# A change to a kernel

A Trainium2 kernel in raw Bass for eight cores. Each change is traced through the code before it is run; then its result is given, and at the end why.

## The inputs

The reference program's inputs, by name, type and shape, before any split over the cores:

~~~text
L0_attn_x: float32 [4, 4096, 1024]
L0_attn_Wqkv_w: float32 [3072, 1024]
L0_attn_Wqkv_b: float32 [3072]
L0_attn_out_w: float32 [1024, 1024]
L0_attn_out_b: float32 [1024]
L0_ffn_wqkv: float32 [2, 1024, 1536]
L0_ffn_q_scale: float32 [2, 64]
L0_ffn_k_scale: float32 [2, 64]
L0_ffn_wo: float32 [2, 512, 1024]
L0_ffn_ln_g: float32 [2, 1024]
L0_ffn_ln_b: float32 [2, 1024]
L0_ffn_w1: float32 [2, 1024, 5460]
L0_ffn_b1: float32 [2, 5460]
L0_ffn_w2: float32 [2, 2730, 1024]
L0_ffn_b2: float32 [2, 1024]
L1_attn_Wq: float32 [1024, 1024]
L1_attn_Wk: float32 [1024, 1024]
L1_attn_Wv: float32 [1024, 1024]
L1_ffn_weight: float32 [1024, 1024]
L1_ffn_gate_w: float32 [8, 1024]
L1_ffn_lora_U: float32 [8, 16, 1024]
L1_ffn_lora_V: float32 [8, 1024, 16]
~~~

## The kernel

This version passes the check below. Parts that the changes do not touch are left out, as marked.

~~~python
import contextlib
import numpy as np
import concourse.bass as bass
import concourse.mybir as mybir
from concourse.bass_utils import run_bass_kernel_spmd
F32 = mybir.dt.float32
BF16 = mybir.dt.bfloat16
AF = mybir.ActivationFunctionType
# ... lines 9 to 18 stand in the diff
XWN = 5
# ... lines 20 to 25 left out
    def up(self, event, by=1):
        self.count += by
        self.values[(self.name, event)] = self.count
        return self.sem, by
    def up16(self, event):
        return self.up(event, 16)
    def at(self, event):
        return self.sem, self.values.get((self.name, event), 1)
    def now(self):
        return self.sem, self.count
# ... lines 36 to 39 left out
    def wait_ge(self, sem, value):
        if self.met.get(sem.name, 0) < value:
            self.met[sem.name] = value
            self.engine.wait_ge(sem, value)
def chunks4(lo, hi, w=4):
    return [list(range(j, min(hi, j + w))) for j in range(lo, hi, w)]
# ... lines 46 to 59 left out
class Program:
    def __init__(self, nc, ctx, values):
        self.nc = nc
        E = ctx.enter_context
        def din(name, shape, dt=F32):
            return nc.dram_tensor(name, shape, dt, kind="ExternalInput").ap()
        def dint(name, shape, dt=F32):
            return nc.dram_tensor(name, shape, dt, kind="Internal").ap()
# ... lines 68 to 71 left out
        self.xin = din("xin", [NTOK, D])
# ... lines 73 to 77 left out
        self.mask_sp_d = din("mask_sp", [4, TIL, 640])
        self.tab4_d = din("tab4", [NT, TIL, 256])
# ... lines 80 to 98 left out
        self.w_qkvT_d = din("w_l0a_qkvT", [D, 3 * D])
# ... lines 100 to 106 stand in the diff
        self.z_d = dint("z_d", [NTOK, D])
        self.x2_d = dint("x2_d", [NTOK, D])
        self.w1_st = dint("w1_st", [2, D, 5460], BF16)
        self.w2_st = dint("w2_st", [2, 2730, D], BF16)
        self.XW = sb("XW", [TIL, XWN, D], F32)
        SMB = sb("SMB", [TIL, NTOK + 4 * D], BF16)
        self.frow_b = SMB[0:1, 0:NTOK]
        self.biasq_b = SMB[0:1, NTOK:NTOK + 3 * D]
        self.biaso_b = SMB[0:1, NTOK + 3 * D:NTOK + 4 * D]
# ... lines 116 to 134 left out
        a_tile = self.a_tile = sb("a_tile", [TIL, 4, D], BF16)
# ... lines 136 to 144 left out
        self.mask_base = sb("mask_base_s", [TIL, 640], BF16)
        self.maskcur = sb("maskcur", [TIL, 640], BF16)
# ... lines 147 to 165 left out
        self.tb_raw = PTA[:, 4096:6144].bitcast(F32).rearrange("p (a b) -> p a b", b=256)
# ... lines 167 to 189 left out
        self.S = {n: Sig(E(nc.semaphore(n)), n, values) for n in SIGNALS}
# ... lines 191 to 198 left out
def key_runs(j):
    runs = []
    off = 0
    for t in range(j - 4, j + 1):
# ... lines 203 to 205 left out
        else:
# ... lines 207 to 223 stand in the diff
        for a in range(8):
            for part in range(6):
                s = slice(part * 910, (part + 1) * 910)
                buf = p.w1g_buf[:, len(out) % 2, :, :].rearrange("p a b -> p (a b)")[:, 0:910]
                r = slice(a * TIL, (a + 1) * TIL)
                out.append((p.w_ffn_w1_d[l, r, s], buf, p.w1_st[l, r, s]))
        for a in range(22):
            w = 42 if a == 21 else TIL
            buf = p.w1g_buf[:, len(out) % 2, :, :].rearrange("p a b -> p (a b)")[0:w, 0:1024]
# ... lines 233 to 235 left out
def pool_program(p, e):
    S, w = p.S, Waiter(e)
# ... lines 238 to 247 left out
        e.dma_start(out=p.woT_res[:, a, :], in_=p.w_outT_d[r, :]).then_inc(*S["wres_in"].up16(("A", "o", a)))
# ... lines 249 to 258 stand in the diff
            if n < len(pieces):
                src, buf, _ = pieces[n]
                if n >= 2:
                    w.wait_ge(*S["stage_out%d" % (n % 2)].at(n - 2))
                e.dma_start(out=buf, in_=src).then_inc(*S["stage_in%d" % (n % 2)].up16(n))
                n += 1
    stage_end(p, w, e, 1)
    for l in range(2):
# ... lines 267 to 271 left out
        for c in range(4):
            for nh in range(2):
                e.dma_start(out=p.wo_rhs(c, nh),
                            in_=p.w_ffn_wo_d[l, c * TIL:(c + 1) * TIL, nh * 512:(nh + 1) * 512]
# ... lines 276 to 285 stand in the diff
        e.dma_start(out=p.bet_cur[:], in_=p.bet_d[l]).then_inc(*S["scale_in"].up16(("bet", l)))
# ... lines 287 to 293 left out
    e.dma_start(out=p.mask_base[:, 0:256], in_=p.m1_base_d).then_inc(*S["cast_in"].up16("m1"))
    e.dma_start(out=p.maskcur[:, 0:256], in_=p.m1_sp_d).then_inc(*S["mask_in"].up16("m1"))
    for b in range(len(E_BLOCKS)):
        for ni in range(16):
            ring = ni % 2
            wd = p.w_l1q_d if ni < 8 else p.w_l1k_d
            if b or ni >= 2:
                w.wait_ge(*S["projected"].at(("E", b, ni - 2) if ni >= 2 else ("E", b - 1, 14 + ni)))
# ... lines 302 to 315 left out
def sync_program(p, e):
    S, w = p.S, Waiter(e)
    e.dma_start(out=p.fpart[:], in_=p.fpart_d).then_inc(*S["const_in"].up16("fpart"))
# ... lines 319 to 325 stand in the diff
                    ).then_inc(*S["x_in%d" % (j % XWN)].up16((tag, j)))
    def store_x(j, dst, tag, ready):
        w.wait_ge(*ready)
        e.dma_start(out=dst[j * TIL:(j + 1) * TIL, :], in_=p.XW[:, j % XWN, :]
                    ).then_inc(*S["x_out%d" % (j % XWN)].up16((tag, j)))
    loaded = set()
    pieces = staging(p)
    n = 0
# ... lines 334 to 349 stand in the diff
    w.wait_ge(*S["stage_out1"].now())
# ... lines 351 to 381 stand in the diff
        w.wait_ge(*S["y_out"].now())
# ... lines 383 to 386 left out
        out_d = p.xl2_d if l == 0 else p.z_d
        q_lo = Q_LO[l]
        blocks = ffn_blocks(l)
        for bi, tiles in enumerate(blocks):
            for ii, j in enumerate(tiles):
# ... lines 392 to 396 left out
                e.dma_start(out=p.XW[:, j % XWN, :], in_=p.y_d[j * TIL:(j + 1) * TIL, :]
                            ).then_inc(*S["x_in%d" % (j % XWN)].up16(("C", l, j)))
# ... lines 399 to 443 left out
        stage_end(p, w, e, 3 + 2 * l)
# ... lines 445 to 457 stand in the diff
    for k in range(XWN):
# ... lines 459 to 485 stand in the diff
    for k in range(XWN):
        w.wait_ge(*S["x_out%d" % k].now())
def pe_transposes(p, e, src, n):
    for c in range(n):
        out = p.PS_T[:, c * TIL:(c + 1) * TIL]
        last = e.transpose(out, src(c), p.identb[:])
    return last
def pe_program(p, e):
    S, w = p.S, Waiter(e)
# ... lines 495 to 498 left out
    for b, tiles in enumerate(A_BLOCKS):
        nb = len(tiles)
        cols = nb * TIL
        ring = b % 2
        lo = tiles[0] * TIL
        for ii, j in enumerate(tiles):
            w.wait_ge(*S["dve"].at(("A", b, ii, "norm")))
# ... lines 506 to 523 stand in the diff
                         start=(d == 0), stop=False)
            e.matmul(p.quad[k][:, 0:cols], p.biasq_b[:, ni * TIL:(ni + 1) * TIL], p.frow_b[:, lo:lo + cols],
                     start=False, stop=True).then_inc(*S["projected"].up(("A", b, ni)))
        if b == 0:
            w.wait_ge(*S["wres_in"].at(("A", "o", 7)))
        for ii, j in enumerate(tiles):
            for nh in range(2):
# ... lines 531 to 535 left out
                else:
                    w.wait_ge(*S["act_evicted"].at(("A", b, "v", g - 4)))
# ... lines 538 to 544 left out
        for ii, j in enumerate(tiles):
# ... lines 546 to 549 left out
        w.wait_ge(*S["dve"].at(("A", b, nb - 1, "ktok")))
        w.wait_ge(*S["dve"].at(("A", b, "v", 2 * nb - 2)))
        w.wait_ge(*S["act_evicted"].at(("A", b, "v", 2 * nb - 1)))
        def outputs(ii, j):
            w.wait_ge(*S["act_evicted"].at(("A", j, "o", 1)))
            if ii:
                w.wait_ge(*S["dve"].at(("A", j - 1, "oT")))
            pe_transposes(p, e, lambda c: p.o_tok[:, c * TIL:(c + 1) * TIL], 8
                          ).then_inc(*S["xposed"].up(("A", j, "o")))
            w.wait_ge(*S["dve"].at(("A", j, "oT")))
            if ii:
                w.wait_ge(*S["dve"].at(("A", j - 1, "ynorm")))
            for nh in range(2):
                for c in range(8):
                    e.matmul(p.PS_MM[:, nh, :], p.oT_t[:, c, :], p.woT_res[:, c, nh * 512:(nh + 1) * 512],
                             start=(c == 0), stop=False)
                e.matmul(p.PS_MM[:, nh, :], p.frow_b[:, j * TIL:(j + 1) * TIL],
                         p.biaso_b[:, nh * 512:(nh + 1) * 512], start=False, stop=True
# ... lines 568 to 574 stand in the diff
                    w.wait_ge(*S["dve"].at(("A", j - 1, "masked", g + 2)))
# ... lines 576 to 579 left out
                                  start=True, stop=True)
# ... lines 581 to 591 stand in the diff
                    e.matmul(out, p.sT_m[:, hh, :], p.v_blk[:, ii, h * 64:(h + 1) * 64], start=True, stop=False)
                    mm = e.matmul(out, p.qT_blk[o:o + 64, q, sl], p.state_sb[o:o + 64, q * 64:(q + 1) * 64],
                                  start=False, stop=True)
# ... lines 595 to 608 stand in the diff
        stage_end(p, w, e, 2 + 2 * l)
# ... lines 610 to 615 left out
def pe_ffn_attn(p, e, w, l):
    S = p.S
    q_lo = Q_LO[l]
    blocks = ffn_attn_blocks(l)
    kv_lo = blocks[0][0]
    def prep(j, free):
        w.wait_ge(*S["act_evicted"].at(("B", l, j, "h")))
        if free:
# ... lines 624 to 637 stand in the diff
            if ii == 0 and bi:
# ... lines 639 to 641 left out
            for part in range(3):
                if g >= 4:
                    bg = g - 4
                    sig = S["act_evicted"] if bg % 3 == 1 else S["dve"]
                    w.wait_ge(*sig.at(("B", l, tiles[bg // 3], bg % 3)))
# ... lines 647 to 650 left out
                mm.then_inc(*S["projected"].up(("B", l, j, part)))
                g += 1
        for ii, j in enumerate(tiles):
            w.wait_ge(*S["dve"].at(("B", l, bi, "qfb")))
            w.wait_ge(*S["dve"].at(prev))
# ... lines 656 to 661 left out
            prev = ("B", l, j, "kT")
# ... lines 663 to 665 left out
        for ii, j in enumerate(tiles):
# ... lines 667 to 684 left out
            for h in range(8):
# ... lines 686 to 691 left out
                prev = ("B", l, j, "PT", h)
# ... lines 693 to 703 left out
            prev = ("B", l, j, "oT")
# ... lines 705 to 711 left out
    S = p.S
    w.wait_ge(*S["scale_in"].at(("b2", l)))
    for bi, tiles in enumerate(ffn_blocks(l)):
        nb = len(tiles)
        cols = nb * TIL
        for ii, j in enumerate(tiles):
# ... lines 718 to 756 left out
def pe_l1_attn(p, e, w):
    S = p.S
    prev = None
    w.wait_ge(*S["wres_in"].at(("E", 7)))
    for b, tiles in enumerate(E_BLOCKS):
        nb = len(tiles)
        cols = nb * TIL
        ring = b % 2
        for ii, j in enumerate(tiles):
# ... lines 766 to 770 left out
            prev = ("E", j, "xhT")
        w.wait_ge(*S["dve"].at(prev))
        for ni in range(16):
# ... lines 774 to 776 left out
            elif ni >= 2:
                w.wait_ge(*S["act_evicted"].at(("E", b, "q", ni - 2)))
# ... lines 779 to 783 left out
            mm.then_inc(*S["projected"].up(("E", b, ni)))
        for ii, j in enumerate(tiles):
            for nh in range(2):
# ... lines 787 to 790 left out
                mm.then_inc(*S["projected"].up(("E", j, "v", nh)))
        w.wait_ge(*S["dve"].at(("E", tiles[-1], "v", 1)))
# ... lines 793 to 806 stand in the diff
# ... lines 807 to 813 left out
            for h in range(16):
# ... lines 815 to 817 left out
                w.wait_ge(*S["dve"].at(prev))
                pe_transposes(p, e, lambda c: p.Pm[:, c * TIL:(c + 1) * TIL], 2
# ... lines 820 to 826 stand in the diff
# ... lines 827 to 830 left out
                mm.then_inc(*S["attended"].up(("E", j, h)))
def pe_l1_ffn(p, e, w):
# ... lines 833 to 839 stand in the diff
        pe_transposes(p, e, lambda c: p.o_tok[:, c * TIL:(c + 1) * TIL], 8
                      ).then_inc(*S["xposed"].up(("F", j, "h")))
        w.wait_ge(*S["dve"].at(("F", j, "oT")))
# ... lines 843 to 845 left out
# ... lines 846 to 852 stand in the diff
# ... lines 853 to 856 left out
        prev = ("F", j, "loraT")
        w.wait_ge(*S["dve"].at(prev))
# ... lines 859 to 861 left out
def act_squares(p, e, w, src, col, ready, event):
    S = p.S
    w.wait_ge(*ready)
    w.wait_ge(*S["act_stat"].now())
    e.activation(p.junk[:, 0:src.shape[-1]], src, AF.Square, bias=0.0, scale=1.0,
                 accum_out=p.stat[:, col:col + 1]).then_inc(*S["act_stat"].up(event))
def act_sqrt(p, e, w, sl, event):
    S = p.S
    w.wait_ge(*S["dve"].at(event + ("var",)))
    e.activation(p.stat2[:, sl], p.stat[:, sl], AF.Sqrt, bias=0.0, scale=1.0
                 ).then_inc(*S["act_stat"].up(event + ("std",)))
def act_copy(p, e, out, src, scale=1.0):
    return e.activation(out, src, AF.Identity, bias=0.0, scale=scale)
def act_program(p, e):
    S, w = p.S, Waiter(e)
    w.wait_ge(*S["dve"].at("init"))
    for b, tiles in enumerate(A_BLOCKS):
# ... lines 879 to 889 stand in the diff
        for g in range(1, 2 * nb, 2):
            w.wait_ge(*S["projected"].at(("A", b, "v", g)))
            act_copy(p, e, p.v_blk[:, g // 2, 512:1024], p.quad[g % 4]
                     ).then_inc(*S["act_evicted"].up(("A", b, "v", g)))
        def evict_o(ii, j):
            for bank in range(2):
                w.wait_ge(*S["attended"].at(("A", j, 2 * bank + 1)))
                if ii:
                    w.wait_ge(*S["xposed"].at(("A", j - 1, "o")))
                act_copy(p, e, p.o_tok[:, bank * 512:(bank + 1) * 512], p.PS_O[:, bank, :]
                         ).then_inc(*S["act_evicted"].up(("A", j, "o", bank)))
        def norm_o(j):
            w.wait_ge(*S["act_stat"].now())
            for nh in range(2):
                w.wait_ge(*S["outproj"].at(("A", j, nh)))
# ... lines 905 to 915 stand in the diff
# ... lines 916 to 918 left out
    for b, tiles in enumerate(D_BLOCKS):
        for ii, j in enumerate(tiles):
            act_squares(p, e, w, p.A2W[:, j % 4, :], ii, S["a2_in%d" % (j % 4)].at(("D", j)), ("D", b, "sq", ii))
        act_sqrt(p, e, w, slice(0, len(tiles)), ("D", b))
# ... lines 923 to 927 left out
def act_ffn_attn(p, e, w, l):
    S = p.S
    q_lo = Q_LO[l]
    blocks = ffn_attn_blocks(l)
    kv_lo = blocks[0][0]
    def prep(j):
        if l == 0:
            act_squares(p, e, w, p.XW[:, j % XWN, :], 0, S["x_in%d" % (j % XWN)].at(("B", l, j)), ("B", l, j, "sq"))
            act_sqrt(p, e, w, slice(0, 1), ("B", l, j))
# ... lines 937 to 946 stand in the diff
            prep(j)
            w.wait_ge(*S["projected"].at(("B", l, j, 1)))
            if bi:
                w.wait_ge(*S["dve"].at(("B", l, bi - 1, "kfb")))
            act_copy(p, e, p.kraw[:, ii, :], p.quad[(ii * 3 + 1) % 4]).then_inc(*S["act_evicted"].up(("B", l, j, 1)))
        for side in range(2):
# ... lines 953 to 956 left out
            else:
                w.wait_ge(*S["act_evicted"].at(("B", l, tiles[-1], 1)))
                w.wait_ge(*S["dve"].at(("B", l, bi, "qfb")))
            w.wait_ge(*S["act_stat"].now())
            e.activation(p.junk2v[:, 0:nb, :], raw[:, 0:nb, :], AF.Square, bias=0.0, scale=1.0
                         ).then_inc(*S["act_stat"].up(("B", l, bi, "sq", side)))
# ... lines 963 to 965 left out
        for ii, j in enumerate(tiles):
# ... lines 967 to 982 left out
def act_ffn(p, e, w, l):
    S = p.S
    w.wait_ge(*S["const_in"].at(("b1g", l)))
    for bi, tiles in enumerate(ffn_blocks(l)):
        nb = len(tiles)
# ... lines 988 to 990 left out
        for ii, j in enumerate(tiles):
            act_squares(p, e, w, p.A2W[:, ii, :], ii, S["a2_in%d" % ii].at(("C", l, j)), ("C", l, bi, "sq", ii))
        act_sqrt(p, e, w, slice(0, nb), ("C", l, bi))
        for cc in range(22):
            wd = 42 if cc == 21 else TIL
            w.wait_ge(*S["projected"].at(("C", l, bi, cc)))
# ... lines 997 to 1002 left out
def act_l1_attn(p, e, w):
    S = p.S
    for b, tiles in enumerate(E_BLOCKS):
        nb = len(tiles)
        cols = nb * TIL
        for ii, j in enumerate(tiles):
            if b and ii == 0:
                w.wait_ge(*S["dve"].at(("E", j - 1, "x3")))
            act_squares(p, e, w, p.XW[:, j % XWN, :], ii, S["x_in%d" % (j % XWN)].at(("E", j)), ("E", b, "sq", ii))
# ... lines 1012 to 1018 stand in the diff
            w.wait_ge(*S["projected"].at(("E", b, ni)))
# ... lines 1020 to 1027 stand in the diff
                    w.wait_ge(*S["xposed"].at(("E", j, "P", h - 1)))
# ... lines 1029 to 1031 left out
            w.wait_ge(*S["attended"].at(("E", j, 15)))
            w.wait_ge(*S["dve"].at(("E", j, "inv", 15)))
            for h in range(16):
                act_copy(p, e, p.ynorm[:, h * 64:(h + 1) * 64], p.PS_O[:, h // 8, (h % 8) * 64:(h % 8 + 1) * 64],
                         p.stati[:, 40 + h:41 + h]).then_inc(*S["act_evicted"].up(("E", j, "o", h)))
# ... lines 1037 to 1039 left out
    S = p.S
    for b, tiles in enumerate(F_BLOCKS):
        if b:
            w.wait_ge(*S["dve"].at(("F", tiles[0] - 1, "x4")))
        for ii, j in enumerate(tiles):
            act_squares(p, e, w, p.XW[:, j % XWN, :], ii, S["x_in%d" % (j % XWN)].at(("F", j)), ("F", b, "sq", ii))
        act_sqrt(p, e, w, slice(0, len(tiles)), ("F", b))
        for ii, j in enumerate(tiles):
# ... lines 1048 to 1061 left out
    V = p.S["dve"]
# ... lines 1063 to 1075 left out
    V = p.S["dve"]
    e.reduce_sum(p.stat2[:, col:col + 1].unsqueeze(2), src.unsqueeze(1), axis=AX.X).then_inc(*V.up(None))
def dve_two_halves(p, e, w, squares, event):
    V = p.S["dve"]
# ... lines 1080 to 1090 left out
def dve_spread(p, e, dst, event, n=8):
    V = p.S["dve"]
# ... lines 1093 to 1096 left out
def dve_program(p, e):
    S, w = p.S, Waiter(e)
    V = S["dve"]
# ... lines 1100 to 1106 left out
    for b, tiles in enumerate(A_BLOCKS):
        nb = len(tiles)
        cols = nb * TIL
        ring = b % 2
        for ii, j in enumerate(tiles):
# ... lines 1112 to 1115 left out
        for ii, j in enumerate(tiles):
            e.tensor_scalar(p.a_tile[:, ii, :], p.XW[:, j % XWN, :], p.statm[:, ii:ii + 1], p.stati[:, ii:ii + 1],
                            op0=ALU.subtract, op1=ALU.mult).then_inc(*V.up(("A", b, ii, "norm")))
        for ii, j in enumerate(tiles):
            w.wait_ge(*S["xposed"].at(("A", b, ii, "x")))
            dve_spread(p, e, lambda h: p.xhT[:, ring, 4 * h:4 * h + 4, ii * TIL:(ii + 1) * TIL], ("A", b, ii, "xhT"))
        for ni in range(8, 16):
            w.wait_ge(*S["projected"].at(("A", b, ni)))
            e.tensor_copy(p.kT_blk[:, ni - 8, 0:cols], p.quad[ni % 4][:, 0:cols]).then_inc(*V.up(("A", b, "k", ni)))
        for g in range(0, 2 * nb, 2):
            w.wait_ge(*S["projected"].at(("A", b, "v", g)))
            e.tensor_copy(p.v_blk[:, g // 2, 0:512], p.quad[g % 4]).then_inc(*V.up(("A", b, "v", g)))
        for ii, j in enumerate(tiles):
# ... lines 1129 to 1131 left out
        def outputs(j):
            w.wait_ge(*S["xposed"].at(("A", j, "o")))
            dve_spread(p, e, lambda h: p.oT_t[:, 4 * h:4 * h + 4, :], ("A", j, "oT"))
        def finish(j):
            dve_two_halves(p, e, w, lambda nh: S["act_stat"].at(("A", j, "osq", nh)), ("A", j, "o"))
            V.up(("A", j, "ynorm"), 0)
            w.wait_ge(*V.now())
            e.tensor_tensor(p.XW[:, j % XWN, :], p.XW[:, j % XWN, :], p.ynorm[:], op=ALU.add
# ... lines 1140 to 1146 stand in the diff
                w.wait_ge(*V.now())
# ... lines 1148 to 1150 left out
                                ).then_inc(*V.up(("A", j, "masked", g)))
# ... lines 1152 to 1164 stand in the diff
        stage_end(p, w, e, 2 + 2 * l)
        dve_ffn(p, e, w, l)
        stage_end(p, w, e, 3 + 2 * l)
    for b, tiles in enumerate(D_BLOCKS):
        for ii, j in enumerate(tiles):
# ... lines 1170 to 1172 left out
        dve_var(p, e, w, slice(0, len(tiles)), S["act_stat"].at(("D", b, "sq", len(tiles) - 1)), ("D", b))
        for ii, j in enumerate(tiles):
# ... lines 1175 to 1178 left out
            w.wait_ge(*S["x_in%d" % (j % XWN)].at(("D", j)))
# ... lines 1180 to 1185 left out
def dve_ffn_attn(p, e, w, l):
    S, V = p.S, p.S["dve"]
    q_lo = Q_LO[l]
    blocks = ffn_attn_blocks(l)
    kv_lo = blocks[0][0]
    w.wait_ge(*S["const_in"].at(("qs4", l)))
    def prep(j):
        if l == 0:
            w.wait_ge(*S["x_in%d" % (j % XWN)].at(("B", l, j)))
# ... lines 1195 to 1201 stand in the diff
        w.wait_ge(*S["xposed"].at(("B", l, j, "h")))
        hr = p.hT_ring[:, j % 2, :].rearrange("p (a b) -> p a b", b=129)
        hp = p.hT_ring[:, (j + 1) % 2, :].rearrange("p (a b) -> p a b", b=129)
        if j - 2 >= kv_lo:
            w.wait_ge(*S["projected"].at(("B", l, j - 2, 2)))
        w.wait_ge(*V.now())
# ... lines 1208 to 1214 stand in the diff
        w.wait_ge(*V.now())
        for t4 in range(4):
            sc = p.qs4[:, (0 if t4 < 2 else 2) + t4 % 2, :].unsqueeze(1).broadcast_to([TIL, nb, 64])
            e.tensor_tensor(p.tb_f[:, 0:nb, t4 * 64:(t4 + 1) * 64], p.tb_raw[:, 0:nb, t4 * 64:(t4 + 1) * 64], sc,
                            op=ALU.mult).then_inc(*V.up(("B", l, bi, "tbf")))
        for ii, j in enumerate(tiles):
            prep(j)
            w.wait_ge(*S["projected"].at(("B", l, j, 0)))
            w.wait_ge(*V.now())
            e.tensor_copy(p.qraw[:, ii, :], p.quad[(ii * 3) % 4]).then_inc(*V.up(("B", l, j, 0)))
            w.wait_ge(*S["projected"].at(("B", l, j, 2)))
            e.tensor_copy(p.v_roll[:, j % 8, :], p.quad[(ii * 3 + 2) % 4]).then_inc(*V.up(("B", l, j, 2)))
        for side in range(2):
# ... lines 1228 to 1255 left out
            if bi and side == 0:
                w.wait_ge(*S["xposed"].at(("B", l, blocks[bi - 1][-1], "k")))
            e.tensor_tensor(fb[:, 0:nb, :], p.junk2v[:, 0:nb, :], p.junk3v[:, 0:nb, :], op=ALU.add
                            ).then_inc(*V.up(("B", l, bi, "qfb" if side == 0 else "kfb")))
        for ii, j in enumerate(tiles):
# ... lines 1261 to 1263 left out
            dve_spread(p, e, lambda h: p.kT_roll[:, :, (j % 8) * TIL:(j % 8 + 1) * TIL], ("B", l, j, "kT"), 4)
# ... lines 1265 to 1271 stand in the diff
            else:
                w.wait_ge(*S["cast_in"].at(("mask", l)))
            slots = [p.PS_S, p.PS_MM[:].rearrange("p a b -> p (a b)")]
            for h in range(8):
# ... lines 1276 to 1284 left out
                if h == 0 and j > q_lo:
                    w.wait_ge(*S["act_evicted"].at(("B", l, j - 1, "o", 7)))
# ... lines 1287 to 1302 left out
def dve_ffn(p, e, w, l):
    S, V = p.S, p.S["dve"]
    w.wait_ge(*S["const_in"].at(("b1g", l)))
    w.wait_ge(*S["scale_in"].at(("b2", l)))
    for bi, tiles in enumerate(ffn_blocks(l)):
        nb = len(tiles)
        cols = nb * TIL
        for ii, j in enumerate(tiles):
# ... lines 1311 to 1314 left out
        for ii, j in enumerate(tiles):
# ... lines 1316 to 1323 left out
            e.tensor_tensor(p.o_tok[:], p.junk[:], p.bet_cur[:], op=ALU.add).then_inc(*V.up(("C", l, j, "h")))
# ... lines 1325 to 1332 left out
        for half in range(2):
            for ti, j in enumerate(tiles):
                w.wait_ge(*S["outproj"].at(("C", l, bi, "b", half, ti)))
                w.wait_ge(*S["act_stat"].at(("C", l, bi, "sq", ti)))
                c = slice(half * 512, (half + 1) * 512)
                e.scalar_tensor_tensor(p.A2W[:, ti, c], p.quad[ti], p.fpart[:, j:j + 1], p.XW[:, j % XWN, c],
                                       op0=ALU.mult, op1=ALU.add).then_inc(*V.up(("C", l, bi, half, ti, "out")))
        w.wait_ge(*V.now())
def dve_l1_attn(p, e, w):
# ... lines 1342 to 1347 stand in the diff
        for ii, j in enumerate(tiles):
            w.wait_ge(*S["x_in%d" % (j % XWN)].at(("E", j)))
            dve_row_sum(p, e, w, p.XW[:, j % XWN, :], ii)
        w.wait_ge(*V.now())
        dve_var(p, e, w, slice(0, nb), S["act_stat"].at(("E", b, "sq", nb - 1)), ("E", b))
        for ii, j in enumerate(tiles):
            if ii:
                w.wait_ge(*S["act_evicted"].at(("E", j - 1, "h")))
            e.tensor_scalar(p.junk[:], p.XW[:, j % XWN, :], p.statm[:, ii:ii + 1], p.stati[:, ii:ii + 1],
                            op0=ALU.subtract, op1=ALU.mult).then_inc(*V.up(("E", b, "norm", ii)))
            w.wait_ge(*S["xposed"].at(("E", j, "h")))
            dve_spread(p, e, lambda h: p.xhT[:, ring, 4 * h:4 * h + 4, ii * TIL:(ii + 1) * TIL], ("E", j, "xhT"))
        for ni in range(8, 16):
            w.wait_ge(*S["projected"].at(("E", b, ni)))
# ... lines 1362 to 1364 left out
        for ii, j in enumerate(tiles):
            for nh in range(2):
                w.wait_ge(*S["projected"].at(("E", j, "v", nh)))
# ... lines 1368 to 1376 stand in the diff
                if h:
                    w.wait_ge(*S["act_gate"].at(("E", j, h - 1)))
                e.tensor_tensor(p.Sm[:, 0:256], p.PS_S[:, 0:256], mk[:, 0:256], op=ALU.add
# ... lines 1380 to 1386 left out
                if h:
                    w.wait_ge(*S["attended"].at(("E", j, h - 1)))
                e.tensor_copy(p.PT5[:, 0:2, :], p.PS_T[:, 0:256].rearrange("p (a b) -> p a b", b=TIL)
                              ).then_inc(*V.up(("E", j, "PT", h)))
            w.wait_ge(*S["act_evicted"].at(("E", j, "o", 15)))
# ... lines 1392 to 1408 left out
    S, V = p.S, p.S["dve"]
    for b, tiles in enumerate(F_BLOCKS):
        for ii, j in enumerate(tiles):
# ... lines 1412 to 1414 left out
        dve_var(p, e, w, slice(0, len(tiles)), S["act_stat"].at(("F", b, "sq", len(tiles) - 1)), ("F", b))
        for ii, j in enumerate(tiles):
# ... lines 1417 to 1442 left out
def build_once(values):
    nc = bass.Bass("TRN2", target_bir_lowering=False)
    with contextlib.ExitStack() as ctx:
        p = Program(nc, ctx, values)
        with nc.Block() as block:
            @block.sync
            def _(sync):
                sync_program(p, sync)
            @block.gpsimd
            def _(gpsimd):
                pool_program(p, gpsimd)
            @block.tensor
            def _(tensor):
                pe_program(p, tensor)
            @block.vector
            def _(vector):
                dve_program(p, vector)
            @block.scalar
            def _(scalar):
# ... lines 1462 to 1467 left out
def _rot_tables(t):
# ... lines 1469 to 1483 left out
    return np.concatenate([Aq, Bq, Ak, Bk], axis=1).astype(np.float32)
def _host_prep(L0_attn_x):
    B = L0_attn_x.shape[0]
    base = np.zeros((TIL, 640), np.float32)
    r = np.arange(TIL)[:, None]
    c = np.arange(640)[None, :]
    base[~((c >= r) & (c <= r + 512))] = NEG
# ... lines 1491 to 1501 stand in the diff
            for j in range(NT):
# ... lines 1503 to 1515 stand in the diff
            c1 = np.arange(256)[None, :]
            allowed = ((c1 >= 64) & (c1 <= 128 + r1) & (r1 < 64)) | \
# ... lines 1518 to 1526 stand in the diff
                              m1_base=m1b, m1_sp=m1s))
    return cores
def _host_consts():
    ident = np.eye(TIL, dtype=np.float32)
    causalT = np.triu(np.ones((TIL, TIL), np.float32))
    return dict(ident=ident, causalT=causalT)
def _host_weights(i):
    qs = np.asarray(i["L0_ffn_q_scale"], np.float32)
# ... lines 1535 to 1574 left out
def kernel(**inputs):
    x = np.asarray(inputs["L0_attn_x"], np.float32)
    B = x.shape[0]
    cores = _host_prep(x)
    consts = _host_consts()
    wmap = _host_weights(inputs)
# ... lines 1581 to 1588 stand in the diff
~~~

## The check

Each version is built for the chip and then run in the instruction-level simulator with its race detector on. The run must end, and the outputs must be finite and agree with the reference within bounds. A version can fail by a data race, a semaphore race, a deadlock, NaN or inf, wrong values, a read of memory that it has not written, or a refusal by the build. The simulator fills memory that was never written with NaN and refuses most reads of bytes that still belong to an earlier tile. The race detector takes semaphore waits and drains, with what follows from them, as order. Queue order serves between TensorE's matmuls and transposes, except in the row-tile case below; on another engine it does not order a compute instruction's write after an earlier compute instruction's read, whatever the distance. It also counts as data races, when nothing orders them, two engines on one PSUM bank and 32-partition quadrant, reads included; two matmuls from different row tiles of one tiling mode into one bank and quadrant; and two Pool instructions in which different Q7 cores both read or both write the same 16 partitions, the cores being counted from each operand's start partition. A wait on an engine's compute instruction covers its earlier compute instructions. Most reads of SBUF or PSUM bytes last written under another tensor's name are refused, padding included.

## Change 1, to the kernel above

~~~diff
--- before.py
+++ after.py
@@ -9,10 +9,10 @@
 ALU = mybir.AluOpType
 AX = mybir.AxisListType
 TIL = 128
-HALO = 2176
-OWN = 2048
-NT = (HALO + OWN) // TIL
-NTOK = HALO + OWN
+NT = 32
+NTOK = NT * TIL
+OUT_LO = 15
+X1_LO = 8
 D = 1024
 NEG = -1.0e30
 EPS = 1e-5
@@ -100,7 +100,7 @@
         self.b_qkv_d = din("b_l0a_qkv", [1, 3 * D])
         self.w_outT_d = din("w_l0a_outT", [D, D])
         self.b_out_d = din("b_l0a_out", [1, D])
-        self.xout = nc.dram_tensor("xout", [OWN, D], F32, kind="ExternalOutput").ap()
+        self.xout = nc.dram_tensor("xout", [(NT - OUT_LO) * TIL, D], F32, kind="ExternalOutput").ap()
         self.x1_d = dint("x1_d", [NTOK, D])
         self.y_d = dint("y_d", [NTOK, D])
         self.xl2_d = dint("xl2_d", [NTOK, D])
@@ -207,17 +207,19 @@
             runs.append([off, r, TIL])
         off += TIL
     return runs
+def qk_lo(b):
+    return 0 if A_BLOCKS[b][0] >= X1_LO else 8
 def parity_heads(g):
     return [2 * k + g % 2 for k in range(4 * (g // 2), 4 * (g // 2) + 4)]
 A_BLOCKS = chunks4(0, NT)
 def ffn_attn_blocks(l):
-    return chunks4(1 if l == 0 else 9, NT)
+    return chunks4(X1_LO if l == 0 else 12, NT)
 def ffn_blocks(l):
-    return chunks4(8 if l == 0 else 16, NT)
-Q_LO = (8, 16)
-D_BLOCKS = chunks4(16, NT)
-E_BLOCKS = chunks4(16, NT)
-F_BLOCKS = chunks4(17, NT)
+    return chunks4(Q_LO[l], NT)
+Q_LO = (12, OUT_LO)
+D_BLOCKS = chunks4(OUT_LO, NT)
+E_BLOCKS = chunks4(OUT_LO, NT)
+F_BLOCKS = chunks4(OUT_LO, NT)
 def staging(p):
     out = []
     for l in range(2):
@@ -249,10 +251,11 @@
     pieces = staging(p)
     n = 0
     for b in range(len(A_BLOCKS)):
-        for ni in range(16):
+        for ni in range(qk_lo(b), 16):
             ring = ni % 2
-            if b or ni >= 2:
-                w.wait_ge(*S["projected"].at(("A", b, ni - 2) if ni >= 2 else ("A", b - 1, 14 + ni)))
+            if b or ni >= 10:
+                w.wait_ge(*S["projected"].at(("A", b, ni - 2) if ni >= qk_lo(b) + 2
+                                             else ("A", b - 1, 14 + ni % 2)))
             e.dma_start(out=p.wqk_buf[:, ring, :, :],
                         in_=p.w_qkvT_d[:, ni * TIL:(ni + 1) * TIL].rearrange("(a p) b -> p a b", p=TIL)
                         ).then_inc(*S["wqk_in%d" % ring].up16(("A", b, ni)))
@@ -276,10 +279,10 @@
                             ).then_inc(*S["wres_in"].up16(("B", l, "o", c, nh)))
         e.dma_start(out=p.mask_base[:], in_=p.mask_base_d).then_inc(*S["cast_in"].up16(("mask", l)))
         for j in range(Q_LO[l], NT):
-            if 17 <= j <= 20:
-                if j > 17:
+            if 15 <= j <= 18:
+                if j > 15:
                     w.wait_ge(*S["dve"].at(("B", l, j - 1, "masked", 7)))
-                e.dma_start(out=p.maskcur[:], in_=p.mask_sp_d[j - 17]).then_inc(*S["mask_in"].up16((l, j)))
+                e.dma_start(out=p.maskcur[:], in_=p.mask_sp_d[j - 15]).then_inc(*S["mask_in"].up16((l, j)))
         stage_end(p, w, e, 2 + 2 * l)
         e.dma_start(out=p.gam_cur[:], in_=p.gam_d[l]).then_inc(*S["scale_in"].up16(("gam", l)))
         w.wait_ge(*S["scale_in"].at(("gam", l)))
@@ -319,7 +322,7 @@
     w.wait_ge(*S["const_in"].at("fpart"))
     e.dma_start(out=p.causalT[:], in_=p.causalT_d).then_inc(*S["const_in"].up16("causalT"))
     def load_x(j, src, tag):
-        if j - XWN >= 0 and (tag, j - XWN) in loaded:
+        if (tag, j - XWN) in loaded and (tag != "A" or j - XWN >= X1_LO):
             w.wait_ge(*S["x_out%d" % (j % XWN)].at((tag, j - XWN)))
         loaded.add((tag, j))
         e.dma_start(out=p.XW[:, j % XWN, :], in_=src[j * TIL:(j + 1) * TIL, :]
@@ -334,16 +337,23 @@
     for j in range(XWN):
         load_x(j, p.xin, "A")
     for b, tiles in enumerate(A_BLOCKS):
-        for _ in range(16):
+        for _ in range(qk_lo(b), 16):
             if n < len(pieces):
                 _, buf, dst = pieces[n]
                 w.wait_ge(*S["stage_in%d" % (n % 2)].at(n))
                 e.dma_start(out=dst, in_=buf).then_inc(*S["stage_out%d" % (n % 2)].up16(n))
                 n += 1
-        for j in tiles:
-            store_x(j, p.x1_d, "A", S["dve"].at(("A", j, "x1")))
-            if j + XWN < NT:
-                load_x(j + XWN, p.xin, "A")
+        for ii, j in enumerate(tiles):
+            if j >= X1_LO:
+                store_x(j, p.x1_d, "A", S["dve"].at(("A", j, "x1")))
+                if j + XWN < NT:
+                    load_x(j + XWN, p.xin, "A")
+            else:
+                w.wait_ge(*S["dve"].at(("A", b, ii, "norm")))
+                w.wait_ge(*S["act_stat"].at(("A", b, "sq", ii)))
+                e.dma_start(out=p.XW[:, j % XWN, :], in_=p.xin[(j + XWN) * TIL:(j + XWN + 1) * TIL, :]
+                            ).then_inc(*S["x_in%d" % (j % XWN)].up16(("A", j + XWN)))
+                loaded.add(("A", j + XWN))
     for k in range(XWN):
         w.wait_ge(*S["x_out%d" % k].now())
     w.wait_ge(*S["stage_out0"].now())
@@ -351,31 +361,30 @@
     stage_end(p, w, e, 1)
     for l in range(2):
         e.dma_start(out=p.qs4[:], in_=p.qs4_d[l]).then_inc(*S["const_in"].up16(("qs4", l)))
-        src, kv_lo = (p.x1_d, 1) if l == 0 else (p.xl2_d, 9)
+        src, kv_lo = (p.x1_d, X1_LO) if l == 0 else (p.xl2_d, 12)
         blocks = ffn_attn_blocks(l)
-        for bi, tiles in enumerate([[kv_lo - 1]] + blocks):
+        for bi, tiles in enumerate(blocks):
             if bi:
-                if bi > 1:
-                    w.wait_ge(*S["dve"].at(("B", l, bi - 2, "tbf")))
-                i0 = tiles[0]
-                e.dma_start(out=p.tb_raw[:, 0:len(tiles), :],
-                            in_=p.tab4_d[i0:i0 + len(tiles)].rearrange("a p b -> p a b")
-                            ).then_inc(*S["table_in"].up16((l, bi - 1)))
+                w.wait_ge(*S["dve"].at(("B", l, bi - 1, "tbf")))
+            i0 = tiles[0]
+            e.dma_start(out=p.tb_raw[:, 0:len(tiles), :],
+                        in_=p.tab4_d[i0:i0 + len(tiles)].rearrange("a p b -> p a b")
+                        ).then_inc(*S["table_in"].up16((l, bi)))
             for j in tiles:
                 if l == 0:
-                    if j - XWN >= kv_lo - 1:
+                    if j - XWN >= kv_lo:
                         w.wait_ge(*S["dve"].at(("B", l, j - XWN, "norm")))
                     e.dma_start(out=p.XW[:, j % XWN, :], in_=src[j * TIL:(j + 1) * TIL, :]
                                 ).then_inc(*S["x_in%d" % (j % XWN)].up16(("B", l, j)))
                 else:
-                    if j - 4 >= kv_lo - 1:
+                    if j - 4 >= kv_lo:
                         w.wait_ge(*S["act_evicted"].at(("B", l, j - 4, "h")))
                         if j - 4 >= Q_LO[l]:
                             w.wait_ge(*S["dve"].at(("B", l, j - 4, "y", 1)))
                     e.dma_start(out=p.A2W[:, j % 4, :], in_=src[j * TIL:(j + 1) * TIL, :]
                                 ).then_inc(*S["a2_in%d" % (j % 4)].up16(("B", l, j)))
             for j in tiles:
-                if j >= Q_LO[l] and bi:
+                if j >= Q_LO[l]:
                     w.wait_ge(*S["dve"].at(("B", l, j, "y", 1)))
                     e.dma_start(out=p.y_d[j * TIL:(j + 1) * TIL, :], in_=p.ynorm[:]
                                 ).then_inc(*S["y_out"].up16((l, j)))
@@ -445,13 +454,13 @@
     loaded.clear()
     def load_d(j):
         load_x(j, p.x1_d, "D")
-        if j - 4 >= 16:
+        if j - 4 >= OUT_LO:
             w.wait_ge(*S["dve"].at(("D", j - 4, "y")))
         e.dma_start(out=p.A2W[:, j % 4, :], in_=p.z_d[j * TIL:(j + 1) * TIL, :]
                     ).then_inc(*S["a2_in%d" % (j % 4)].up16(("D", j)))
-    for j in range(16, 20):
+    for j in range(OUT_LO, OUT_LO + 4):
         load_d(j)
-    for j in range(16, NT):
+    for j in range(OUT_LO, NT):
         store_x(j, p.x2_d, "D", S["dve"].at(("D", j, "x2")))
         if j + 4 < NT:
             load_d(j + 4)
@@ -459,27 +468,21 @@
         w.wait_ge(*S["x_out%d" % k].now())
     stage_end(p, w, e, 6)
     loaded.clear()
-    for j in range(16, 16 + XWN):
+    for j in range(OUT_LO, OUT_LO + XWN):
         load_x(j, p.x2_d, "E")
-    for j in range(16, NT):
-        if j >= 17:
-            store_x(j, p.z_d, "E", S["dve"].at(("E", j, "x3")))
+    for j in range(OUT_LO, NT):
+        store_x(j, p.z_d, "E", S["dve"].at(("E", j, "x3")))
         if j + XWN < NT:
-            if j == 16:
-                w.wait_ge(*S["dve"].at(("E", 0, "norm", 0)))
-                e.dma_start(out=p.XW[:, 21 % XWN, :], in_=p.x2_d[21 * TIL:22 * TIL, :]
-                            ).then_inc(*S["x_in%d" % (21 % XWN)].up16(("E", 21)))
-            else:
-                load_x(j + XWN, p.x2_d, "E")
+            load_x(j + XWN, p.x2_d, "E")
     for k in range(XWN):
         w.wait_ge(*S["x_out%d" % k].now())
     stage_end(p, w, e, 7)
     loaded.clear()
-    for j in range(17, 17 + XWN):
+    for j in range(OUT_LO, OUT_LO + XWN):
         load_x(j, p.z_d, "F")
-    for j in range(17, NT):
+    for j in range(OUT_LO, NT):
         w.wait_ge(*S["dve"].at(("F", j, "x4")))
-        e.dma_start(out=p.xout[(j - 17) * TIL:(j - 16) * TIL, :], in_=p.XW[:, j % XWN, :]
+        e.dma_start(out=p.xout[(j - OUT_LO) * TIL:(j - OUT_LO + 1) * TIL, :], in_=p.XW[:, j % XWN, :]
                     ).then_inc(*S["x_out%d" % (j % XWN)].up16(("F", j)))
         if j + XWN < NT:
             load_x(j + XWN, p.z_d, "F")
@@ -506,18 +509,21 @@
             if ii:
                 w.wait_ge(*S["dve"].at(("A", b, ii - 1, "xhT")))
             elif b:
-                w.wait_ge(*S["dve"].at(("A", tiles[0] - 1, "oT")))
+                w.wait_ge(*S["dve"].at(("A", tiles[0] - 1, "oT") if qk_lo(b - 1) == 0 else ("A", b - 1, 3, "ktok")))
             pe_transposes(p, e, lambda c: p.a_tile[:, ii, c * TIL:(c + 1) * TIL], 8
                           ).then_inc(*S["xposed"].up(("A", b, ii, "x")))
         w.wait_ge(*S["dve"].at(("A", b, nb - 1, "xhT")))
-        if b:
+        if b and qk_lo(b - 1) == 0:
             w.wait_ge(*S["dve"].at(("A", tiles[0] - 1, "ynorm")))
-        for ni in range(16):
+        elif b:
+            w.wait_ge(*S["dve"].at(("A", b - 1, "v", 6)))
+            w.wait_ge(*S["act_evicted"].at(("A", b - 1, "v", 7)))
+        for ni in range(qk_lo(b), 16):
             k = ni % 4
             w.wait_ge(*S["wqk_in%d" % (ni % 2)].at(("A", b, ni)))
             if ni >= 12:
                 w.wait_ge(*S["dve"].at(("A", b, "k", ni - 4)))
-            elif ni >= 4:
+            elif ni >= qk_lo(b) + 4:
                 w.wait_ge(*S["act_evicted"].at(("A", b, "q", ni - 4)))
             for d in range(8):
                 e.matmul(p.quad[k][:, 0:cols], p.wqk_buf[:, ni % 2, d, :], p.xhT[:, ring, d, 0:cols],
@@ -568,7 +574,7 @@
                          ).then_inc(*S["outproj"].up(("A", j, nh)))
         for ii, j in enumerate(tiles):
             sl = slice(ii * TIL, (ii + 1) * TIL)
-            for g in range(4):
+            for g in range(4 if j >= X1_LO else 0):
                 if g >= 2:
                     w.wait_ge(*S["dve"].at(("A", j, "masked", g - 2)))
                 elif ii:
@@ -581,11 +587,9 @@
                 mm.then_inc(*S["scored"].up(("A", j, g)))
                 w.wait_ge(*S["dve"].at(("A", j, "masked", g)))
                 if g == 0:
-                    if j:
-                        w.wait_ge(*S["dve"].at(("A", j - 1, "state")))
+                    w.wait_ge(*S["dve"].at(("A", j - 1, "state")))
+                    if j > X1_LO:
                         w.wait_ge(*S["act_evicted"].at(("A", j - 1, "o", 1)))
-                    else:
-                        w.wait_ge(*S["dve"].at("init"))
                 for hh, h in enumerate(parity_heads(g)):
                     q, o = h // 2, (h % 2) * 64
                     out = p.PS_O[:, h // 8, (h % 8) * 64:(h % 8 + 1) * 64]
@@ -595,14 +599,17 @@
                 mm.then_inc(*S["attended"].up(("A", j, g)))
             if j:
                 w.wait_ge(*S["dve"].at(("A", j - 1, "stacc")))
+            else:
+                w.wait_ge(*S["dve"].at("init"))
             for h in range(16):
                 q, o = h // 2, (h % 2) * 64
                 mm = e.matmul(p.PS_ST[o:o + 64, q * 64:(q + 1) * 64], p.ktok_blk[:, ii, h * 64:(h + 1) * 64],
                               p.v_blk[:, ii, h * 64:(h + 1) * 64], start=True, stop=True, tile_position=(0, o))
             mm.then_inc(*S["stated"].up(("A", j)))
-            if ii:
+            if ii and j >= X1_LO:
                 outputs(ii - 1, j - 1)
-        outputs(nb - 1, tiles[-1])
+        if tiles[0] >= X1_LO:
+            outputs(nb - 1, tiles[-1])
     stage_end(p, w, e, 1)
     for l in range(2):
         pe_ffn_attn(p, e, w, l)
@@ -624,14 +631,13 @@
             w.wait_ge(*free)
         pe_transposes(p, e, lambda c: p.o_tok[:, c * TIL:(c + 1) * TIL], 8
                       ).then_inc(*S["xposed"].up(("B", l, j, "h")))
-    prep(kv_lo - 1, None)
     w.wait_ge(*S["cast_in"].at(("mask", l)))
     w.wait_ge(*S["wres_in"].at(("B", l, "o", 3, 1)))
-    prev = ("B", l, kv_lo - 1, "hT")
+    prev = None
     for bi, tiles in enumerate(blocks):
         g = 0
         for ii, j in enumerate(tiles):
-            prep(j, S["dve"].at(prev))
+            prep(j, prev and S["dve"].at(prev))
             prev = ("B", l, j, "hT")
             w.wait_ge(*S["dve"].at(("B", l, j, "h")))
             hr = p.hT_ring[:, j % 2, :].rearrange("p (a b) -> p a b", b=129)
@@ -793,14 +799,12 @@
         w.wait_ge(*S["act_evicted"].at(("E", b, "q", 7)))
         w.wait_ge(*S["mask_in"].at("m1"))
         for ii, j in enumerate(tiles):
-            if j < 17:
-                continue
             inside = (j - 1) in tiles
             def scores(h):
                 q, o = h // 2, (h % 2) * 64
                 if h:
                     w.wait_ge(*S["dve"].at(("E", j, "masked", h - 1)))
-                elif j > 17:
+                elif j > OUT_LO:
                     w.wait_ge(*S["dve"].at(("E", j - 1, "masked", 15)))
                 for si in range(2):
                     sl = (j - 1 + si) % 4
@@ -820,7 +824,7 @@
                               ).then_inc(*S["xposed"].up(("E", j, "P", h)))
                 prev = ("E", j, "PT", h)
                 w.wait_ge(*S["dve"].at(prev))
-                if h == 0 and j > 17:
+                if h == 0 and j > OUT_LO:
                     w.wait_ge(*S["act_evicted"].at(("E", j - 1, "o", 15)))
                 for si in range(2):
                     vals = p.ktok_blk[:, (j - 1 + si) % 4, h * 64:(h + 1) * 64]
@@ -833,7 +837,7 @@
     S = p.S
     prev = None
     w.wait_ge(*S["wres_in"].at(("F", "V")))
-    for j in range(17, NT):
+    for j in range(OUT_LO, NT):
         w.wait_ge(*S["act_evicted"].at(("F", j, "h")))
         if prev:
             w.wait_ge(*S["dve"].at(prev))
@@ -846,7 +850,7 @@
         for d in range(8):
             mm = e.matmul(p.PS_S[:, 0:TIL], p.oT_t[:, d, :], p.U_buf[:, d, :], start=(d == 0), stop=(d == 7))
         mm.then_inc(*S["projected"].up(("F", j)))
-        if j > 17:
+        if j > OUT_LO:
             w.wait_ge(*S["dve"].at(("F", j - 1, "ynorm")))
         for nh in range(2):
             for d in range(8):
@@ -879,11 +883,11 @@
         nb = len(tiles)
         cols = nb * TIL
         if b:
-            w.wait_ge(*S["dve"].at(("A", tiles[0] - 1, "x1")))
+            w.wait_ge(*S["dve"].at(("A", tiles[0] - 1, "x1") if qk_lo(b - 1) == 0 else ("A", b - 1, 3, "norm")))
         for ii, j in enumerate(tiles):
             act_squares(p, e, w, p.XW[:, j % XWN, :], ii, S["x_in%d" % (j % XWN)].at(("A", j)), ("A", b, "sq", ii))
         act_sqrt(p, e, w, slice(0, nb), ("A", b))
-        for ni in range(8):
+        for ni in range(qk_lo(b), 8):
             w.wait_ge(*S["projected"].at(("A", b, ni)))
             act_copy(p, e, p.qT_blk[:, ni, 0:cols], p.quad[ni % 4][:, 0:cols], p.cst[:, 0:1]
                      ).then_inc(*S["act_evicted"].up(("A", b, "q", ni)))
@@ -905,11 +909,12 @@
                 e.activation(p.junk[:, nh * 512:(nh + 1) * 512], p.PS_MM[:, nh, :], AF.Square, bias=0.0, scale=1.0,
                              accum_out=p.stat[:, 8 + nh:9 + nh]).then_inc(*S["act_stat"].up(("A", j, "osq", nh)))
             act_sqrt(p, e, w, slice(8, 9), ("A", j, "o"))
-        for ii, j in enumerate(tiles):
-            evict_o(ii, j)
-            if ii:
-                norm_o(j - 1)
-        norm_o(tiles[-1])
+        if tiles[0] >= X1_LO:
+            for ii, j in enumerate(tiles):
+                evict_o(ii, j)
+                if ii:
+                    norm_o(j - 1)
+            norm_o(tiles[-1])
     stage_end(p, w, e, 1)
     for l in range(2):
         act_ffn_attn(p, e, w, l)
@@ -937,10 +942,9 @@
             w.wait_ge(*S["dve"].at(("B", l, j, "norm")))
         else:
             w.wait_ge(*S["a2_in%d" % (j % 4)].at(("B", l, j)))
-        if j >= kv_lo:
+        if j > kv_lo:
             w.wait_ge(*S["xposed"].at(("B", l, j - 1, "h")))
         act_copy(p, e, p.o_tok[:], p.A2W[:, j % 4, :]).then_inc(*S["act_evicted"].up(("B", l, j, "h")))
-    prep(kv_lo - 1)
     for bi, tiles in enumerate(blocks):
         nb = len(tiles)
         for ii, j in enumerate(tiles):
@@ -1012,7 +1016,7 @@
         act_sqrt(p, e, w, slice(0, nb), ("E", b))
         for ii, j in enumerate(tiles):
             w.wait_ge(*S["dve"].at(("E", b, "norm", ii)))
-            if j > 16:
+            if j > OUT_LO:
                 w.wait_ge(*S["xposed"].at(("E", j - 1, "h")))
             act_copy(p, e, p.o_tok[:], p.junk[:]).then_inc(*S["act_evicted"].up(("E", j, "h")))
         for ni in range(8):
@@ -1020,8 +1024,6 @@
             act_copy(p, e, p.qT_blk[:, ni, 0:cols], p.PS_MM[:, ni % 2, 0:cols], p.cst[:, 0:1]
                      ).then_inc(*S["act_evicted"].up(("E", b, "q", ni)))
         for ii, j in enumerate(tiles):
-            if j < 17:
-                continue
             for h in range(16):
                 w.wait_ge(*S["dve"].at(("E", j, "max", h)))
                 if h:
@@ -1140,7 +1142,7 @@
                             ).then_inc(*V.up(("A", j, "x1")))
             w.wait_ge(*V.now())
         for ii, j in enumerate(tiles):
-            for g in range(4):
+            for g in range(4 if j >= X1_LO else 0):
                 w.wait_ge(*S["scored"].at(("A", j, g)))
                 if g:
                     w.wait_ge(*S["attended"].at(("A", j, g - 1)))
@@ -1152,13 +1154,15 @@
             w.wait_ge(*S["stated"].at(("A", j)))
             e.tensor_tensor(p.state_acc[:], p.state_acc[:], p.PS_ST[:], op=ALU.add).then_inc(*V.up(("A", j, "stacc")))
             w.wait_ge(*V.now())
-            w.wait_ge(*S["attended"].at(("A", j, 3)))
+            if j >= X1_LO:
+                w.wait_ge(*S["attended"].at(("A", j, 3)))
             e.tensor_copy(p.state_sb[:], p.state_acc[:]).then_inc(*V.up(("A", j, "state")))
-            if ii:
+            if ii and j >= X1_LO:
                 outputs(j - 1)
                 finish(j - 1)
-        outputs(tiles[-1])
-        finish(tiles[-1])
+        if tiles[0] >= X1_LO:
+            outputs(tiles[-1])
+            finish(tiles[-1])
     stage_end(p, w, e, 1)
     for l in range(2):
         dve_ffn_attn(p, e, w, l)
@@ -1195,7 +1199,7 @@
             dve_row_sum(p, e, w, p.XW[:, j % XWN, :], 0)
             w.wait_ge(*V.now())
             dve_var(p, e, w, slice(0, 1), S["act_stat"].at(("B", l, j, "sq")), ("B", l, j))
-            if j - 4 >= kv_lo - 1:
+            if j - 4 >= kv_lo:
                 w.wait_ge(*S["act_evicted"].at(("B", l, j - 4, "h")))
             e.tensor_scalar(p.A2W[:, j % 4, :], p.XW[:, j % XWN, :], p.statm[:, 0:1], p.stati[:, 0:1],
                             op0=ALU.subtract, op1=ALU.mult).then_inc(*V.up(("B", l, j, "norm")))
@@ -1208,7 +1212,6 @@
         dve_spread(p, e, lambda h: hr[:, 4 * h:4 * h + 4, 1:129], ("B", l, j, "hT"))
         w.wait_ge(*V.now())
         e.tensor_copy(hr[:, :, 0:1], hp[:, :, 128:129]).then_inc(*V.up(("B", l, j, "h")))
-    prep(kv_lo - 1)
     for bi, tiles in enumerate(blocks):
         nb = len(tiles)
         w.wait_ge(*S["table_in"].at((l, bi)))
@@ -1265,7 +1268,7 @@
         for ii, j in enumerate(tiles):
             if j < q_lo:
                 continue
-            special = 17 <= j <= 20
+            special = 15 <= j <= 18
             mk = p.maskcur if special else p.mask_base
             if special:
                 w.wait_ge(*S["mask_in"].at((l, j)))
@@ -1342,6 +1345,8 @@
     S, V = p.S, p.S["dve"]
     w.wait_ge(*S["cast_in"].at("m1"))
     w.wait_ge(*S["mask_in"].at("m1"))
+    e.memset(p.a_tile[:, 0:2, :], 0.0).then_inc(*V.up("no_prev"))
+    w.wait_ge(*V.now())
     for b, tiles in enumerate(E_BLOCKS):
         nb = len(tiles)
         ring = b % 2
@@ -1368,9 +1373,7 @@
                 e.tensor_copy(p.ktok_blk[:, j % 4, nh * 512:(nh + 1) * 512], p.PS_MM[:, nh, :]
                               ).then_inc(*V.up(("E", j, "v", nh)))
         for ii, j in enumerate(tiles):
-            if j < 17:
-                continue
-            mk = p.maskcur if j == 17 else p.mask_base
+            mk = p.maskcur if j == OUT_LO else p.mask_base
             for h in range(16):
                 w.wait_ge(*S["scored"].at(("E", j, h)))
                 w.wait_ge(*V.now())
@@ -1491,11 +1494,9 @@
     cores = []
     for b in range(B):
         for h in range(2):
-            s = h * OWN
-            lo = s - HALO
-            pad = max(0, -lo)
+            pad = OUT_LO * TIL if h == 0 else 0
             xsl = np.zeros((NTOK, D), np.float32)
-            xsl[pad:] = np.asarray(L0_attn_x[b, max(0, lo):s + OWN], np.float32)
+            xsl[pad:] = np.asarray(L0_attn_x[b, 0:NTOK - pad], np.float32)
             frow = np.zeros((1, NTOK), np.float32)
             frow[0, pad:] = 1.0
             fpart = np.zeros((TIL, NT), np.float32)
@@ -1503,13 +1504,13 @@
                 fpart[:, j] = (j * TIL + np.arange(TIL)) >= pad
             msp = np.zeros((4, TIL, 640), np.float32)
             for q in range(4):
-                lj = (17 + q) * TIL
+                lj = (OUT_LO + q) * TIL
                 cut = pad - lj + 512
                 m = base.copy()
-                if cut > 0:
+                if pad and cut > 0:
                     m[:, 0:cut] += NEG
                 msp[q] = m
-            tglob = np.arange(NTOK, dtype=np.float64) + (s - HALO)
+            tglob = np.arange(NTOK, dtype=np.float64) - pad
             tab = _rot_tables(tglob).reshape(NT, TIL, 256)
             m1b = np.zeros((TIL, 256), np.float32)
             r1 = np.arange(TIL)[:, None]
@@ -1518,9 +1519,8 @@
                       ((c1 >= 128) & (c1 <= 128 + r1) & (r1 >= 64))
             m1b[~allowed] = NEG
             m1s = m1b.copy()
-            cut1 = pad - 2048
-            if cut1 > 0:
-                m1s[:, 0:cut1] += NEG
+            if pad:
+                m1s[:, 0:TIL] += NEG
             cores.append(dict(xin=np.ascontiguousarray(xsl), frow=frow,
                               fpart=fpart, mask_base=base, mask_sp=msp,
                               tab4=np.ascontiguousarray(tab),
@@ -1581,8 +1581,9 @@
     nc = build_nc()
     in_maps = [dict(c, **consts, **wmap) for c in cores]
     res = run_bass_kernel_spmd(nc, in_maps, core_ids=list(range(8)))
-    out = np.zeros((B, 2 * OWN, D), np.float32)
-    for ci in range(8):
-        b, h = ci // 2, ci % 2
-        out[b, h * OWN:(h + 1) * OWN] = res.results[ci]["xout"]
+    out = np.zeros((B, NTOK, D), np.float32)
+    n0 = NTOK - OUT_LO * TIL
+    for b in range(B):
+        out[b, 0:n0] = res.results[2 * b]["xout"]
+        out[b, n0:] = res.results[2 * b + 1]["xout"][2 * n0 - NTOK:]
     return out
~~~

### Trace

1. The diff, in order.
- Constants: `NT` goes from 33 to 32, with `OUT_LO = 15` and `X1_LO = 8`. `xout` has 17 tiles.
- `qk_lo(b)` is 8 for A blocks 0 and 1, else 0. B starts at 8 and 12, `Q_LO` is (12, 15), and C, D, E and F follow.
- Pool: the `wqk_buf` loop is shorter for blocks 0 and 1. Special masks move to tiles 15..18.
- Sync: the same loop bound sits around the stage-out. Tiles below 8 are not stored. B loses its pre-tile, and D, E and F are re-based.
- PE, ACT, DVE: in A, tiles below 8 only build the state. `prep(kv_lo - 1)` is gone. E runs tile 15 with a zeroed `a_tile[:, 0:2, :]`.
- Host: new padding, masks and output assembly.

2. A weight ring, `wqk_buf[:, ni % 2]`. Block 0 trips: ni = 8 and 9 take no wait, and ni = 10 waits for ("A", 0, 8). Block 1, ni = 8: `ni >= qk_lo(b) + 2` is false, so it waits for ("A", 0, 14). Block 2, ni = 0, waits for ("A", 1, 14), and ni = 15 waits for ("A", 2, 13). All these events are produced, since PE runs 8..15 in blocks 0 and 1. The ring is guarded.

3. Does the shortened loop still carry everything else that rode on it? The staging of the FFN weights sits in its body. On Pool, `if n < len(pieces):` is indented under `for ni in range(qk_lo(b), 16)`, moving one piece per trip. On sync, the store to `dst` is under `for _ in range(qk_lo(b), 16)`, again one per trip. After Pool's `n += 1` the next printed line is `stage_end(p, w, e, 1)`. On sync the tile loop and the final waits follow. Neither has a loop for leftover pieces.

4. Counting pieces. `staging` gives, for each l, 8 × 6 = 48 pieces for `w1_st`. Then `for a in range(22)` uses a buffer of `[0:w, 0:1024]`, a whole row block of `w2_st` (21 × 128 + 42 = 2730 rows). The append itself is in left-out lines, but the buffer's full width of 1024 = D means one piece per a. That makes 70 per l and 140 in all.
Trips before: 33 tiles give 9 blocks, 9 × 16 = 144, enough for 140. Trips now: 8 blocks, 2 × 8 + 6 × 16 = 112. So pieces 112..139 are never moved.

5. Which are they? l = 1 begins at piece 70, so 112 is its piece 42 = 7 × 6: row block a = 7, all six parts, `w1_st[1, 896:1024, :]`. Pieces 118..139 are the whole of `w2_st[1]`. Both are `Internal` DRAM tensors, and no other printed line writes them.
Does this hang? Pool and sync both stop at 112, and `stage_out0`/`stage_out1` are waited on at `.now()`, so the counts agree and the run goes on to phase C of l = 1. The lines that load those weights there are left out, but that FFN has no other printed source of bf16 weights, and it runs on `ffn_blocks(1)` = tiles 15..31.

6. Does anything fail before phase C of l = 1? XW in A: for j = 0 sync waits for ("A", 0, 0, "norm") and ("A", 0, "sq", 0), then loads tile 5 into slot 0, so both readers have finished. For j = 7 it loads tile 12 into slot 2. For j = 8, `store_x` and then `load_x(13)` waits for x_out of tile 8. This is ordered, and tile 31 needs no reload.

7. A PSUM. Block 1, ni = 8..11 write quads 0..3 without a k wait. The new waits for ("A", 0, "v", 6) on DVE and ("A", 0, "v", 7) on ACT cover evictions 4..7, the last users of these quads. Block 2's q groups pass through the same branch. `PS_T` waits for ("A", b - 1, 3, "ktok"). `PS_ST` waits for stacc of j - 1, or "init" at j = 0. `state_sb` for j < 8 has no PE reader; at j = 8, PE's g = 0 waits for ("A", 7, "state"), and DVE overwrites it only after ("A", 8, 3) attended. The order holds.

8. The first B tile without its pre-tile. At j = 8, `tensor_copy(hr[:, :, 0:1], hp[:, :, 128:129])` reads ring slot 1, column 128. The earlier j = 0 also read slot 1 there; who initialises it is in left-out lines, so nothing is concluded. In value, in layer 0's B the first token of tile 8 reaches only row 0 of tile 12. In layer 1 this reaches rows 0 to 3 of tile 16, which the E mask (`c1 >= 64`) hides from tile 17. The host drops 2 × 2176 − 4096 = 256 rows, tiles 15 and 16, for h = 1.

9. Layer 1, tile 15 asks for key tiles 11..15, but B starts at 12. Slot 11 % 8 = 3 last took tile 27 of layer 0. For h = 0 cut = 1920 − 1920 + 512 masks it; for h = 1 the tile is discarded. Whether phase C reuses those bytes lies in left-out lines, so this is only a risk.

10. B sync: the table for bi = 1 waits for ("B", l, 0, "tbf"), and the XW load of tile 13 waits for tile 8's norm. No cycle appears. Mask tiles 15..18 load one at a time behind masked 7. E: `no_prev` zeroes two `a_tile` rows before block 0. How PE picks them up is in left-out lines; the first 128 columns are masked for h = 0.

11. Weighing. The missing 28 pieces are certain on every schedule: layer 1's FFN loads rows of `w1_st[1]` and all of `w2_st[1]` that nothing wrote. The simulator fills those bytes with NaN, so the form is either a refused read of unwritten memory or NaN in the output. The unwritten read comes first. The risks of steps 8 and 9 rank below it. The forecast is a failure by a read of never-written DRAM.

Verdict before the run: it reads memory that it has not written, or goes out of bounds (chance of passing: 4 in 100).

### Result

The version produced NaN or inf.

~~~text
NonfiniteError: w1_st has 16384 nan elements, 12.5%
~~~

## Trying a fix

Steps 3 to 5 found this fault. The 16384 NaN elements are 128 × 128, and 12.5% is one of eight row blocks, matching `a = 7` of `w1_st[1]`. Both engines must move pieces 112 to 139, which also covers `w2_st[1]`, before `stage_end(p, w, e, 1)`.

~~~diff
--- before.py
+++ after.py
@@ -266,4 +266,9 @@
                 e.dma_start(out=buf, in_=src).then_inc(*S["stage_in%d" % (n % 2)].up16(n))
                 n += 1
+    while n < len(pieces):
+        src, buf, _ = pieces[n]
+        w.wait_ge(*S["stage_out%d" % (n % 2)].at(n - 2))
+        e.dma_start(out=buf, in_=src).then_inc(*S["stage_in%d" % (n % 2)].up16(n))
+        n += 1
     stage_end(p, w, e, 1)
     for l in range(2):
@@ -355,4 +360,9 @@
                             ).then_inc(*S["x_in%d" % (j % XWN)].up16(("A", j + XWN)))
                 loaded.add(("A", j + XWN))
+    while n < len(pieces):
+        _, buf, dst = pieces[n]
+        w.wait_ge(*S["stage_in%d" % (n % 2)].at(n))
+        e.dma_start(out=dst, in_=buf).then_inc(*S["stage_out%d" % (n % 2)].up16(n))
+        n += 1
     for k in range(XWN):
         w.wait_ge(*S["x_out%d" % k].now())
~~~

Both queues now carry all 140 pieces with the same two-buffer handshake, and sync's final `stage_out0` and `stage_out1` waits cover the added stores. Pool's tail waits only for stores that sync reaches after phase A, so no cycle appears. Later faults may have been hidden: E's `sl = (j - 1 + si) % 4` now meets blocks that start at tile 15, where `ii` and `j % 4` differ, and the left-out key copies may depend on that. Chance of passing: 60 in 100.

The patched version passed the check.

The pass confirms that both tails together cure the fault; nothing was run on a chip, and neither hunk was tested alone. "Pool's tail waits only for stores that sync reaches after phase A" is false: pieces 112 and 113 wait for stores 110 and 111, inside phase A's loop. The worry about key copies guessed at left-out lines.

## Why change 1 failed

The check's text gives the deciding rule: memory that was never written holds NaN. Before the change, 9 × 16 = 144 trips carried the 140 pieces, taking the partly hidden `a` loop as one append each; that margin of four was the only protection, since no loop moved what was left. A chip would be harmed too, by the code: these `Internal` tensors would hold whatever was there before, and layer 1's FFN would use it (not run).

The trace in hindsight. Steps 3 to 5 decided it, and their counts hold. The form was missed: step 11 says "The unwritten read comes first", but the run was classed as NaN or inf, found in `w1_st` itself. The count rested on the left-out append in step 4, and the message names no row. The `w2_st[1]` loss is likely and was not reached. The doubts of steps 8, 9 and 10, on the ring column, the slot of tile 11 and `a_tile`, rested on left-out lines. The patched version has the same lines there and passed, which settles them for the simulator's check only.

To carry over. When a change shortens a loop, count the trips against every other job that advances once per trip in its body, on each engine that mirrors the loop, and look for a loop that finishes what is left.
